# A change to a kernel

A Trainium2 kernel in raw Bass. Each change is traced through the code before it is run; then its result is given, and at the end why.

## The inputs

The reference program's inputs, by name, type and shape:

~~~text
x: float32 [1250, 768]
src: int32 [21250]
dst: int32 [21250]
edge_type_8: int32 [21250]
L0_gnn_W1: float32 [8, 768, 768]
L0_gnn_root1: float32 [768, 768]
L0_gnn_b1: float32 [768]
L0_gnn_W2: float32 [8, 768, 768]
L0_gnn_root2: float32 [768, 768]
L0_gnn_b2: float32 [768]
~~~

## The kernel

This version passes the check below. Parts that the changes do not touch are left out, as marked.

~~~python
import math
from contextlib import ExitStack
from itertools import islice
import concourse.bass as bass
from concourse import mybir
def rgcn_residual_layernorm(nc, x, src, dst, etype, w_all, b1, b2, out):
    f32, f32r, bf16, i32 = mybir.dt.float32, mybir.dt.float32r, mybir.dt.bfloat16, mybir.dt.int32
    f16 = mybir.dt.float16
    ALU, ACT, AX = mybir.AluOpType, mybir.ActivationFunctionType, mybir.AxisListType
    N, D = x.shape
    E = src.shape[0]
    Q = w_all.shape[0]
    R = Q // 2 - 1
    P = 128
    K = D // P
    HALF = D // 2
    T = -(-N // P)
    NT = -(-N // T)
    ROWS = [min(NT, N - t * NT) for t in range(T)]
    LOG_P = P.bit_length() - 1
    EP = max(p for p in range(1, P + 1) if E % p == 0)
    EJ = E // EP
    NB = R * T
    SEG = 2 * T
    MEAN_EDGES = NT * E / N / R
    FULL = int(MEAN_EDGES // P)
    OVER = 2
    BLOCKS = FULL + OVER
    assert FULL == 2 and R == 8
    DIV_SHIFT = 17
    DIV = -(-2 ** DIV_SHIFT // NT)
    assert all(d * DIV >> DIV_SHIFT == d // NT for d in range(N)) and N * DIV < 2 ** 24
# ... lines 33 to 37 left out
    TILES = [FULL] * (R - 1) + [FULL + OVER]
# ... lines 39 to 42 left out
    NSPLIT = 4
# ... lines 44 to 47 left out
    assert PLAIN % NSPLIT == 0 and all(n * T % NRAW == 0 for n in TILES)
    STEPS = 2 * T
    BANKS = 4
# ... lines 51 to 59 left out
    assert T % 2 == 0 and STEPS % BANKS == 0 and EJ % CJ == 0 and CHUNKS < STEPS and R == 8 and T == 10
    ctx = ExitStack()
    with ctx:
        def sb(name, shape, dt=f32):
            return ctx.enter_context(nc.sbuf_tensor(name, shape, dt))
        def sem(name):
            return ctx.enter_context(nc.semaphore(name))
        y = nc.dram_tensor("y", (R * N, D), f32).ap()
        inv_table = nc.dram_tensor("inv_table", (P * NB, 1), f32).ap()
        table = nc.dram_tensor("spill_table", (P * SPILL, 2), i32).ap()
        h_high = sb("h_high", [P, K, T * P], f32r)
        h_low = sb("h_low", [P, K, T * P], f32r)
        w_high = sb("w_high", [P, 2, K, HALF], f32r)
        w_low = sb("w_low", [P, 2, K, HALF], f32r)
        w_raw = sb("w_raw", [P, K, HALF])
        y_stage = sb("y_stage", [P, BANKS, HALF])
        bias = sb("bias", [P, D])
# ... lines 77 to 80 left out
        scale = sb("scale", [P, T * BLOCKS])
# ... lines 82 to 88 left out
        inv_count = sb("inv_count", [P, NB])
        identity = sb("identity", [P, P])
        column = sb("column", [P, P], bf16)
        column_i = sb("column_i", [P, P], i32)
        before = sb("before", [P, P], bf16)
        ones = sb("ones", [P, P], bf16)
        eps = sb("eps", [P, 1])
        stats = sb("stats", [P, 2, 2, 6])
        moments = sb("moments", [P, 2, 2])
        std = sb("std", [P, 2, 2])
        shift = sb("shift", [P, 2, 1])
# ... lines 100 to 109 left out
        top = nc.sbuf_base if isinstance(nc.sbuf_base, int) else nc.sbuf_base()
        region = sb("region", [P, (T + NRAW + 2 * NSPLIT + 2) * D + 2 * max(TILES) * P])
# ... lines 112 to 114 left out
        A0, G0, X0 = 0, T * D, (T + NRAW + 2 * NSPLIT) * D
        acc = at("acc", [P, T, D], f32, A0)
        raw = at("raw", [P, NRAW, D], f32, G0)
        g_high = at("g_high", [P, NSPLIT, D], f32r, G0 + NRAW * D)
        g_low = at("g_low", [P, NSPLIT, D], f32r, G0 + (NRAW + NSPLIT) * D)
        x_rows = at("x_rows", [P, 2, D], f32, X0)
        one_hot = at("one_hot", [P, 2, max(TILES), P], f32r, X0 + 2 * D)
        key_hot = at("key_hot", [EP, 2, CJ, NB], bf16, X0 + 2 * D)
        assert 2 * CJ * NB * 2 <= 2 * max(TILES) * P * 4
        is_key = at("is_key", [EP, NB, EJ], bf16, G0)
        assert NB * EJ * 2 <= (NRAW + 2 * NSPLIT) * D * 4
# ... lines 126 to 129 left out
        assert EF + 13 * EJ <= T * D
# ... lines 131 to 143 left out
        assert 2 * CJ * P * 2 <= 2 * D * 4
        prod = ctx.enter_context(nc.psum_tensor("prod", [P, BANKS, 512], f32))
        agg = ctx.enter_context(nc.psum_tensor("agg", [P, 2, 2, 512], f32))
        def block_sums(b):
            return (agg[:, 0, 1, 0:2 * NB], agg[:, 1, 0, 0:2 * NB], agg[:, 1, 1, 0:6 * T])[b]
        spread = agg[:, 1, 1, P:P + 3 * T]
        def turned(n, hh, t):
            return agg[:, t % 2 if n == 0 else 1, hh, 0:HALF]
# ... lines 152 to 154 left out
        relu_done = sem("relu_done")
# ... lines 156 to 188 left out
        y_stored = [sem(f"y_stored{s}") for s in range(BANKS)]
# ... lines 190 to 193 left out
        tile_used = sem("tile_used")
        bucket_added = sem("bucket_added")
        residual_loaded = [sem(f"residual_loaded{t}") for t in range(T)]
        x_biased = sem("x_biased")
        var_ready = sem("var_ready")
        std_ready = sem("std_ready")
        normed = sem("normed")
# ... lines 201 to 216 left out
        def behind(g):
            return LAYER * (g // R) + BEHIND[g % R] if isinstance(g, int) else PLAIN * (g - R) + LAYER
        def tiles(g):
            return TILES[g % R] if isinstance(g, int) else FULL
        def folded(g, b):
            return scaled(g) and b == tiles(g) - 1
        def scaled(g):
            return isinstance(g, int) and g % R == R - 1
        def first_of(g, t):
            return behind(g) + tiles(g) * t
        def tile_range(g, t):
            return range(tiles(g) * t, tiles(g) * (t + 1))
        PAIRED = LAYER
        def raw_slot(g, i):
            n = behind(g) + i if isinstance(g, int) else LAYER + i
# ... lines 232 to 235 left out
        def loads_before(g, i):
            if isinstance(g, int):
                return loads_of(raw_slot(g, i), behind(g) + i)
            return (g - R) * (PLAIN // NRAW) + loads_of(raw_slot(g, i), LAYER + i)
        def freed_by(g, i):
            if not isinstance(g, int):
                return behind(g) + i - NRAW + 1
            n = behind(g) + i
            return 1 + max([m for m in range(n) if (m % NWIDE if m < PAIRED else (m - PAIRED) % NRAW) == raw_slot(g, i)],
                           default=-1)
        def raw_rows(slot):
            return raw[:, slot, :] if slot < NRAW else x_rows[:, slot - NRAW, :]
# ... lines 248 to 251 left out
        def split_slot(g, i):
            return (i + (behind(g) if isinstance(g, int) else LAYER)) % NSPLIT
# ... lines 254 to 278 left out
        def last_pair(t):
            return (agg[:, 0, :, 0:HALF], prod[:, 0:2, 0:HALF], prod[:, 2:4, 0:HALF])[t % 3]
# ... lines 281 to 292 left out
        def bank_of(s):
            return s % BANKS
        block = ctx.enter_context(nc.Block())
        @block.sync
        def _(sp):
            def load_unit(q, h):
                u = unit(q, h)
                if not (isinstance(q, int) and u == 0):
# ... lines 301 to 304 left out
                m = of[q] if isinstance(q, int) else q
                w = w_all[bass.ds(m, 1), :, h * HALF:(h + 1) * HALF].rearrange("o (k p) n -> p (o k) n", p=P)
                sp.dma_start(w_raw[:], w).then_inc(w_loaded, 16)
            def store_y(yc, r, s):
                h, t = divmod(s, T)
                sp.wait_ge(y_staged, STEPS * yc + s + 1)
                for rows in parts_of(t):
                    sp.dma_start(y[bass.ds(r * N + t * NT + rows.start, rows.stop - rows.start),
                                   h * HALF:(h + 1) * HALF],
                                 y_stage[rows, s % BANKS, :]).then_inc(y_stored[s % BANKS], 16)
            def relation(q, yc, r):
                for s in range(STEPS):
                    store_y(yc, r, s)
                    if isinstance(q, int) and q == TABLE_END and s == 3:
                        sp.wait_ge(flags_counted, 1)
                        sp.dma_start(inv_table.rearrange("(p k) o -> p (k o)", p=P), inv_count[:])\
# ... lines 321 to 325 left out
            def load_x(t):
                if t >= 2:
                    sp.wait_ge(transposed, 2 * (t - 1))
                for rows in parts_of(t):
                    sp.dma_start(x_rows[rows, t % 2, :],
                                 x[t * NT + rows.start:t * NT + rows.stop, :]).then_inc(x_loaded[t % 2], 16)
            first = w_all[R:R + 1, :, 0:HALF].rearrange("o (k p) n -> p (o k) n", p=P)
# ... lines 333 to 343 left out
            for s in range(STEPS):
# ... lines 345 to 349 left out
                if s == 10:
                    sp.dma_start(bias[:], b1.rearrange("(o n) -> o n", o=1).to_broadcast([P, D]))\
# ... lines 352 to 358 left out
            for q in range(1, ROOT1):
                relation(q, q, q)
                if q == TABLE_END:
                    sp.wait_ge(bucket_added, 2 + T)
                    sp.dma_start(bias[:], b2.rearrange("(o n) -> o n", o=1).to_broadcast([P, D]))\
# ... lines 364 to 370 left out
            for t in range(T):
                sp.wait_ge(*((normed, t + 1) if t < T - 1 else (last_normed, 1)))
                for rows in parts_of(t):
                    sp.dma_start(out[t * NT + rows.start:t * NT + rows.stop, :], acc[rows, t, :])\
# ... lines 375 to 377 left out
        def _(pool):
            steps = [0]
            def link(ins):
                steps[0] += 1
                ins.then_inc(pool_step, 1)
                pool.wait_ge(pool_step, steps[0])
# ... lines 384 to 387 left out
            pool.memset(eps[:], EPS)
# ... lines 389 to 391 left out
            link(pool.memset(identity[:], 0.0))
            pool.affine_select(out=identity[:], in_=identity[:], compare_op=ALU.not_equal, fill=1.0, base=0,
# ... lines 394 to 400 left out
            def wait_y(layer, r):
                for s in range(BANKS):
                    pool.wait_ge(y_stored[s], 16 * PARTS * (STEPS // BANKS) * (stored_before(layer, r) + 1))
            def gather_tile(g, r, t, b, written):
# ... lines 405 to 408 left out
                pool.indirect_dma_start(raw_rows(slot), None, y[0:written * N, :],
                                        bass.IndirectOffsetOnAxis(
# ... lines 411 to 413 left out
            def load_scale(i):
                pool.indirect_dma_start(scale[:, i:i + 1], None, inv_table,
                                        bass.IndirectOffsetOnAxis(
                                            ap=scale_index[:].rearrange("p t b -> p (t b)")[:, i:i + 1], axis=0),
                                        bounds_check=inv_limit, oob_is_err=False).then_inc(scale_loaded, 16)
            def gather_relation(g, r, written=R, lookups=None):
                for t in range(T):
                    for b in range(tiles(g)):
# ... lines 422 to 424 left out
            def list_spilled():
                pool.wait_ge(table_cleared, 16)
                for j in range(EJ):
                    pool.indirect_dma_start(table, bass.IndirectOffsetOnAxis(ap=position[:, j:j + 1], axis=0),
# ... lines 429 to 434 left out
            def gather_spilled(layer, g):
                pool.wait_ge(positions_ready, 1)
                n = pool.value_load(spill_n[0:1, 0:1], min_val=0, max_val=SPILL)
                with pool.If(n > 0):
                    if layer == 0:
                        list_spilled()
                    pool.wait_ge(low_ready, NRAW + first_of(g, 0))
                    wait_y(layer, R - 1)
                    with pool.Fori(0, n) as i:
                        pool.wait_ge(spill_added[layer], NB * i + 1)
                        pool.tensor_copy(spill_index[:], spilled_edges[:, bass.ds(i, 1), 0])\
# ... lines 446 to 449 left out
                        pool.indirect_dma_start(raw[:, 0, :], None, y,
                                                bass.IndirectOffsetOnAxis(ap=spill_index[:], axis=0),
# ... lines 452 to 457 left out
            link(pool.memset(x_rows[:], 0.0))
# ... lines 459 to 465 left out
            gather_spilled(0, R - 1)
            wait_y(0, R - 1)
            gather_relation(R - 1, R - 1)
            def load_residual(t):
                pool.wait_ge(transposed, 2 * T + 2 * (t + 1))
                pool.dma_start(acc[0:ROWS[t], t, :], x[t * NT:t * NT + ROWS[t], :]).then_inc(residual_loaded[t], 16)
            pool.wait_ge(bias_loaded, 32)
            for t in range(T):
                load_residual(t)
# ... lines 475 to 481 stand in the diff
            gather_spilled(1, 2 * R - 1)
            wait_y(1, R - 1)
            gather_relation(2 * R - 1, R - 1)
        @block.scalar
        def _(act):
            def high_of_unit(q, h, steps=None):
                u = unit(q, h)
                act.wait_ge(w_loaded, 16 * (u + 1))
                if not (isinstance(q, int) and q == 0):
                    act.wait_ge(prod_done, T * (u - 1) if steps is None else steps)
                act.activation(w_high[:, h], w_raw[:], ACT.Copy).then_inc(w_high_ready, 1)
            def high_of_tile(g, i, column):
                slot = raw_slot(g, i)
                act.wait_ge(raw_loaded[slot], 16 * (loads_before(g, i) + 1))
                act.wait_ge(tile_used, behind(g) + i + 1)
                if scaled(g):
                    act.wait_ge(scale_loaded, 16 * T * BLOCKS)
                    act.activation(g_high[:, split_slot(g, i), :], raw_rows(slot), ACT.Copy, scale=scale[:, column:column + 1])\
                        .then_inc(high_ready, 1)
                else:
                    act.activation(g_high[:, split_slot(g, i), :], raw_rows(slot), ACT.Copy).then_inc(high_ready, 1)
            def bucket(g, t):
                for b, i in enumerate(tile_range(g, t)):
                    high_of_tile(g, i, tiles(g) * t + b)
            def high_of_turn(n, t):
# ... lines 507 to 523 stand in the diff
                    for what, g, _, t in actions(s):
                        if what == "sum":
                            bucket(g, t)
                    stage_y(yc, STEPS * q + s, s, bank_of(s))
                    for what, turn, _, t in actions(s):
                        if what == "turn":
                            high_of_turn(turn, t)
                    if s == 1:
                        high_of_unit(q, 1)
# ... lines 533 to 536 left out
            def high_spilled(layer, g):
                act.wait_ge(positions_ready, 1)
                n = act.value_load(spill_n[0:1, 0:1], min_val=0, max_val=SPILL)
                with act.If(n > 0):
                    act.wait_ge(tile_used, NSPLIT + first_of(g, 0))
                    with act.Fori(0, n) as i:
                        act.wait_ge(spill_loaded[layer], i * 16 + 16)
                        act.activation(g_high[:, 0, :], raw[:, 0, :], ACT.Copy).then_inc(spill_high[layer], 1)
                act.end_ifs()
            act.wait_ge(first_loaded, 16)
            act.activation(w_high[:, 0, 0:K // 2], w_raw[:, 0:K // 2], ACT.Copy).then_inc(first_high, 1)
            high_of_turn(0, 0)
            act.wait_ge(w_loaded, 16)
            act.activation(w_high[:, 0, K // 2:K], w_raw[:, K // 2:K], ACT.Copy).then_inc(w_high_ready, 1)
# ... lines 551 to 553 left out
            def copy_keys(c):
# ... lines 555 to 557 left out
                act.activation(key_hot[:, c % 2], is_key[:, :, c * CJ:(c + 1) * CJ].rearrange("p k j -> p j k"), ACT.Copy)\
# ... lines 559 to 569 left out
            def finish(layer):
# ... lines 571 to 574 left out
                for t in range(T):
                    if layer == 0 and t == T - 2:
                        high_of_unit(q + 1, 0, STEPS * q + FIRST_HALF)
                    if t + 1 < T:
                        bucket(g, t + 1)
                    if layer == 0:
                        relu(t)
                        if t:
                            high_of_turn(1, t - 1)
                    else:
                        deviation(t)
                        if t + 1 < T:
# ... lines 587 to 597 stand in the diff
                matrix(q, q, pair_of(q))
            matrix(ROOT1 - 1, ROOT1 - 1, one_relation(R - 2, None))
            finish(0)
            matrix(ROOT1 + 1, stored_before(1, 0), last_turns)
            with act.Fori(1, R) as r:
                matrix(r + ROOT1 + 1, stored_before(1, r), one_relation(r + R - 1, None))
            finish(1)
        @block.tensor
        def _(pe):
# ... lines 607 to 620 stand in the diff
            def unit_ready(q, h):
                pe.wait_ge(w_high_ready, unit(q, h) + 1)
                pe.wait_ge(w_low_ready, unit(q, h) + 1)
            def last_step(layer, s):
                h, t = last_part(s)
                q, stored = (ROOT1, ROOT2)[layer], STEPS * R * (layer + 1)
                if t == 0:
                    unit_ready(q, h)
                    pe.wait_ge(bucket_added, 2 + order_of(layer * R + R - 2, T - 2) + 1)
                elif t < 3:
                    pe.wait_ge(y_staged, stored - BANKS + 2 * (t - 1) + h + 1)
                elif h == 0:
                    pe.wait_ge(bucket_added, 2 + order_of(layer * R + R - 1, t - 3) + 1)
                product(q, h, t, last_pair(t)[:, h, :], open_ended=True).then_inc(prod_done, 1)
            def step(q, s, free):
# ... lines 636 to 640 left out
                product(q, h, t, prod[:, bank_of(s), 0:HALF]).then_inc(prod_done, 1)
            def bucket(g, t, onto=None):
                par = t % 2
                if onto is None:
                    pe.wait_ge(bucket_added, order_of(g, t) + 1)
                to = agg[:, par, :, 0:HALF] if onto is None else onto
                pe.wait_ge(one_hot_ready, order_of(g, t) + 1)
                for b, i in enumerate(tile_range(g, t)):
                    pe.wait_ge(low_ready, NRAW + behind(g) + i + 1)
# ... lines 650 to 656 stand in the diff
                    mm.then_inc(tile_used, 1)
            def last_bucket(g, t):
                pe.wait_ge(one_hot_ready, order_of(g, t) + 1)
                for c in range(2):
# ... lines 661 to 667 stand in the diff
                            mm.then_inc(tile_used, 1)
                    if not c:
                        mm.then_inc(half_summed, 1)
            def sum_rows():
                pe.wait_ge(rows_counted, 1)
                pe.matmul(agg[:, 1, 0, 0:NB], before[0:EP, :], small_bf[0:EP, 1, :], start=True, stop=True)\
                    .then_inc(rows_summed, 1)
            def sum_overs():
                pe.wait_ge(overs_counted, 1)
                pe.matmul(agg[:, 1, 0, 0:T], before[0:EP, :], small_bf[0:EP, 1, 0:T], start=True, stop=True)\
                    .then_inc(overs_summed, 1)
            def sum_flags():
                pe.wait_ge(flags_counted, 1)
                pe.matmul(agg[:, 1, 0, 0:1], before[0:EP, :], small_bf[0:EP, 2, 0:1], start=True, stop=True)
                pe.matmul(agg[:, 1, 1, 0:1], ones[0:EP, :], small_bf[0:EP, 2, 0:1], start=True, stop=True)\
                    .then_inc(flags_summed, 1)
            def sum_spilled(layer, g):
                pe.wait_ge(positions_ready, 1)
                n = pe.value_load(spill_n[0:1, 0:1], min_val=0, max_val=SPILL)
                with pe.If(n > 0):
                    pe.wait_ge(bucket_added, 2 + order_of(g, 0))
                    with pe.Fori(0, n) as i:
                        with pe.Fori(0, NB) as key:
                            pe.wait_ge(spill_low[layer], i + 1)
                            pe.wait_ge(spill_hot[layer], i * NB + key + 1)
                            for part in (g_high, g_low):
                                for c in range(2):
                                    mm = pe.matmul(agg[:, 1, c, 0:HALF], one_hot[:, 0, 0, :],
                                                   part[:, 0, c * HALF:(c + 1) * HALF],
                                                   start=part is g_high, stop=part is g_low, skip_group_check=True)
                            mm.then_inc(spill_summed[layer], 1)
                    pe.wait_ge(spill_added[layer], NB * n + 1)
                pe.end_ifs()
            def turn(n, t):
                if n == 0:
# ... lines 703 to 709 stand in the diff
                        pe.wait_ge(h_low_ready, u - (1 if n else 3))
                    elif n:
                        pe.wait_ge(bucket_added, 2 + order_of(R - 1, 0))
                    transpose_half(rows, hh, turned(n, hh, t))
            def staged(yc):
                def free(s):
                    if isinstance(yc, int) and yc == 0 and s < BANKS:
                        return []
                    return [(y_staged, STEPS * yc + s + 1 - BANKS)]
                return free
            def first_of_second(s):
                wait = [(bucket_added, 2 + order_of(R - 1, T - 3 + s // 2) + 1)] if s < BANKS else \
                    staged(stored_before(1, 0))(s)
                return wait + ([(h_low_ready, 2 * T + 2 * s + 2)] if s < T else [])
            def table_chunk(c):
                pe.wait_ge(hot_ready, c + 1)
                pe.wait_ge(keys_copied, c + 1)
                for j in range(CJ):
# ... lines 728 to 732 left out
                    mm = pe.matmul(agg[:, 0, 0, 0:NB], dst_hot[:, c % 2, j, :], key_hot[:, c % 2, j, :],
                                   start=first, stop=last)
                mm.then_inc(chunk_counted, 1)
# ... lines 736 to 758 left out
            def finish(layer):
                for s in range(STEPS):
                    last_step(layer, s)
                    for what, a, _, t in finishing(layer)(s):
                        if what == "turn":
                            turn(a, t)
                        else:
                            if (layer, t) == (1, T - 1):
                                last_bucket(a, t)
                            else:
                                bucket(a, t, last_pair(t))
# ... lines 770 to 773 left out
            pe.nop().then_inc(tile_used, NSPLIT)
            def warm(n):
                for i in range(n):
                    pe.transpose(prod[:, BANKS - 1, 0:P], identity[:], identity[:])
# ... lines 778 to 796 left out
        def _(dve):
            steps = [0]
            def link(ins):
                steps[0] += 1
                ins.then_inc(dve_step, 1)
                dve.wait_ge(dve_step, steps[0])
            def low_of_unit(u, h=None, part=slice(0, K)):
                dve.wait_ge(w_high_ready, u + 1)
                h = h if h is not None else u % 2
                ins = dve.tensor_tensor(w_low[:, h, part], w_raw[:, part], w_high[:, h, part].bitcast(f32),
                                        ALU.subtract)
                if part.stop == K:
# ... lines 809 to 817 stand in the diff
                par = t % 2
                if not isinstance(g, int):
                    dve.wait_ge(tile_used, NSPLIT + behind(g) + FULL * (t - 1))
                elif (g, t) != (0, 0):
                    dve.wait_ge(tile_used, NSPLIT + first_of(*one_before(g, t)))
                for b in range(tiles(g)):
                    ins = dve.tensor_scalar(one_hot[:, par, b, :], column[:],
                                            dst_local[:, bass.ds(column_of(r, t, b), 1)], None, ALU.is_equal)
                ins.then_inc(one_hot_ready, 1)
            def cut_low(g, t, first=0, stop=FULL + OVER):
                for b, i in list(enumerate(tile_range(g, t)))[first:stop]:
                    dve.wait_ge(high_ready, behind(g) + i + 1)
                    p, low = (P // 2, g_high) if folded(g, b) else (0, g_low)
                    rows, high = raw_rows(raw_slot(g, i))[p:P], g_high[p:P, split_slot(g, i), :].bitcast(f32)
                    if scaled(g):
                        at_scale = tiles(g) * t + b
                        ins = dve.scalar_tensor_tensor(low[p:P, split_slot(g, i), :], rows,
                                                       scale[p:P, at_scale:at_scale + 1], high,
                                                       ALU.mult, ALU.subtract)
                    else:
                        ins = dve.tensor_tensor(low[p:P, split_slot(g, i), :], rows, high, ALU.subtract)
                    ins.then_inc(low_ready, 1)
            def prepare(g, r, t):
# ... lines 841 to 855 stand in the diff
            def low_of_turn(n, t):
                for hh in range(2):
                    u = 2 * T * n + 2 * t + hh
                    low_of_half(u, t, turned(n, hh, t))
            def matrix(q, actions, low_at=((2, 0, K), (12, 0, K))):
                order = [a[1:] for s in range(STEPS) for a in actions(s) if a[0] == "sum"]
                ready = n = 0
                for s in range(STEPS):
                    for what, *a in actions(s):
# ... lines 865 to 877 left out
            def add_spilled(layer, g):
                n = dve.value_load(spill_n[0:1, 0:1], min_val=0, max_val=SPILL)
                def shift_and_sum(i, key):
                    dve.wait_ge(spill_shifted[layer], i * (NB + 1) + key + 1)
                    dve.tensor_scalar(one_hot[:, 0, 0, :], column[:], spill_gid[:], None,
# ... lines 883 to 887 left out
                with dve.If(n > 0):
                    dve.wait_ge(spill_listed, 16)
                    dve.wait_ge(tile_used, NSPLIT + first_of(g, 0))
                    added(g - 1, T - 1)
                    dve.nop().then_inc(spill_added[layer], 1)
                    with dve.Fori(0, n) as i:
                        dve.tensor_copy(spill_gid[:], spilled_edges[:, bass.ds(i, 1), 1])\
                            .then_inc(spill_shifted[layer], 1)
                        dve.wait_ge(spill_high[layer], i + 1)
                        dve.tensor_tensor(g_low[:, 0, :], raw[:, 0, :], g_high[:, 0, :].bitcast(f32),
                                          ALU.subtract).then_inc(spill_low[layer], 1)
# ... lines 899 to 907 stand in the diff
            for slot_x in range(2):
                dve.memset(x_rows[NT // 32 * 32:P, slot_x], 0.0).then_inc(x_cleared, 1)
            dve.wait_ge(consts_set, 1)
            link(dve.tensor_copy(column[:], column_i[:]))
            dve.tensor_copy(row_base[:], row_base_i[:])
            dve.tensor_copy(twice[:, 0:P // 2], identity[0:P // 2, 0:P // 2])
            dve.tensor_copy(twice[:, P // 2:P], identity[0:P // 2, 0:P // 2])
            link(dve.tensor_copy(slot[:], slot_i[:]))
            dve.wait_ge(first_high, 1)
# ... lines 917 to 929 left out
            link(dve.tensor_scalar(tile, dl, float(DIV), None, ALU.mult))
# ... lines 931 to 933 left out
            link(dve.scalar_tensor_tensor(key, etype_f, float(T), tile, ALU.mult, ALU.add))
# ... lines 935 to 963 left out
            link(dve.scalar_tensor_tensor(dl, tile, float(-NT), dl, ALU.mult, ALU.add))
# ... lines 965 to 979 left out
            link(dve.tensor_scalar(small[0:EP, 1, :], agg[0:EP, 1, 0, 0:NB], -1.0, None, ALU.add))
            for b in range(0, NB, SEG):
                link(dve.tensor_tensor_scan(ranks[:].rearrange("p b j -> p (b j)"),
                                            go_on[:].rearrange("p b j -> p (b j)"),
                                            is_key[:, b:b + SEG, :].rearrange("p b j -> p (b j)"),
                                            0.0, ALU.mult, ALU.add))
# ... lines 986 to 989 left out
                for c in range(SEG):
                    ins = dve.scalar_tensor_tensor(ranks[:, c, :], ranks[:, c, :], small[0:EP, 1, b + c:b + c + 1],
                                                   is_key[:, b + c, :], ALU.add, ALU.mult)
                link(ins)
# ... lines 994 to 997 left out
            link(dve.scalar_tensor_tensor(over_bf[:], tile, 1.0, spos, ALU.add, ALU.mult))
# ... lines 999 to 1002 left out
            link(dve.tensor_tensor_scan(ranks[:, 0:T, :].rearrange("p b j -> p (b j)"),
                                        go_on[:, 0:T, :].rearrange("p b j -> p (b j)"),
                                        is_over[:].rearrange("p b j -> p (b j)"), 0.0, ALU.mult, ALU.add))
            dve.wait_ge(overs_summed, 1)
            link(dve.tensor_scalar(small[0:EP, 2, 0:T], agg[0:EP, 1, 0, 0:T], -1.0, None, ALU.add))
            for c in range(T):
                ins = dve.scalar_tensor_tensor(ranks[:, c, :], ranks[:, c, :], small[0:EP, 2, c:c + 1],
                                               is_over[:, c, :], ALU.add, ALU.mult)
            link(ins)
            sum_ranks(place, T)
            low_of_unit(5)
            dve.tensor_scalar(gid, spos, -1.0, 1.0, ALU.mult, ALU.add)
            link(dve.scalar_tensor_tensor(row, rank, float(FULL * P), spos, ALU.is_ge, ALU.add))
            link(dve.tensor_tensor(gid, gid, rank, ALU.mult))
            link(dve.scalar_tensor_tensor(gid, row, float(P), gid, ALU.mult, ALU.add))
# ... lines 1018 to 1021 left out
            dve.scalar_tensor_tensor(at_slot, in_folded, float(-P), place, ALU.mult, ALU.add)
            link(dve.tensor_copy(over_bf[:], in_folded))
            plain, in_fold = over_parts
            link(dve.tensor_tensor(in_fold[:], is_over[:], over_bf[:].unsqueeze(1).to_broadcast([EP, T, EJ]), ALU.mult))
            link(dve.tensor_tensor(plain[:], is_over[:], in_fold[:], ALU.subtract))
            dve.wait_ge(transposed, 2 * T)
            for c in range(CHUNKS):
# ... lines 1029 to 1037 left out
                for n, part in enumerate(over_parts):
                    dve.tensor_tensor(keyed[:, c % 2, :, 3 * T * n:3 * T * (n + 1)].rearrange("p j (t n) -> p j t n", n=3),
                                      part[:, :, cut].rearrange("p t j -> p j t").unsqueeze(3)
                                      .to_broadcast([EP, CJ, T, 3]), values.to_broadcast([EP, CJ, T, 3]), ALU.mult)
                dve.tensor_tensor(keyed[:, c % 2, :, 6 * T:KEYED].rearrange("p j (k n) -> p j k n", n=2),
                                  is_key[:, :, cut].rearrange("p k j -> p j k").unsqueeze(3)
                                  .to_broadcast([EP, CJ, NB, 2]),
                                  values[:, :, :, 0:2].to_broadcast([EP, CJ, NB, 2]), ALU.mult)\
# ... lines 1046 to 1051 left out
            dve.scalar_tensor_tensor(row, etype_f, float(N), src_f, ALU.mult, ALU.add)
            dve.scalar_tensor_tensor(gid, key, float(P), dl, ALU.mult, ALU.add)
# ... lines 1054 to 1067 left out
            for n, (to_dst, to_index, sums) in enumerate(parts):
                if n == FULL + 1:
                    dve.wait_ge(folded_spread, 1)
                dve.tensor_scalar(to_index, sums[:, :, 0], 0.5, float(NOWHERE), ALU.is_lt, ALU.mult)
                ins = dve.tensor_scalar(to_dst, sums[:, :, 1], -1.0, None, ALU.add)
            link(ins)
            for to_dst, to_index, sums in parts:
                ins = dve.scalar_tensor_tensor(to_index, sums[:, :, 0], -1.0, to_index, ALU.add, ALU.add)
            link(ins)
            for b in range(FULL):
                dve.tensor_tensor(main(bucket_index, b), main(index_f, b), row_base[:], ALU.add)
            for b in range(OVER):
                ins = dve.scalar_tensor_tensor(over(bucket_index, b), triples[b][:, :, 2], float(N), over(index_f, b),
                                               ALU.mult, ALU.add)
            link(ins)
            dve.nop().then_inc(indexed, 1)
            dve.nop().then_inc(low_ready, NRAW)
            link(dve.tensor_scalar(inv_count[:], agg[:, 0, 0, 0:NB], 1.0, None, ALU.max))
            link(dve.reciprocal(inv_count[:], inv_count[:]))
            at_scale = small[:, 0, 0:T * BLOCKS].rearrange("p (t b) -> p t b", b=BLOCKS)
            for b in range(FULL):
                ins = dve.scalar_tensor_tensor(at_scale[:, :, b], main(dst_local, b)[:, NB - T:NB], float(NB),
                                               column[:, NB - T:NB], ALU.mult, ALU.add)
            for b in range(OVER):
                ins = dve.scalar_tensor_tensor(at_scale[:, :, FULL + b], triples[b][:, :, 2], float(T),
                                               column[:, 0:T], ALU.mult, ALU.add)
            link(ins)
            for b in range(OVER):
                ins = dve.scalar_tensor_tensor(at_scale[:, :, FULL + b], over(dst_local, b), float(NB),
                                               at_scale[:, :, FULL + b], ALU.mult, ALU.add)
            link(ins)
# ... lines 1099 to 1101 left out
            dve.tensor_scalar(small[0:EP, 2, 0:1], agg[0:EP, 1, 0, 0:1], -1.0, None, ALU.add)
            link(dve.tensor_scalar(small[:, 3, 0:1], agg[:, 1, 1, 0:1], float(P - 1), None, ALU.add))
# ... lines 1104 to 1114 left out
            link(dve.scalar_tensor_tensor(spos, tile, float(SPILL), dl, ALU.mult, ALU.add))
            link(dve.scalar_tensor_tensor(spos, spos, float(-NOWHERE), flag, ALU.add, ALU.mult))
# ... lines 1117 to 1120 left out
            def finish(layer):
# ... lines 1122 to 1126 left out
                for t in range(T):
# ... lines 1128 to 1135 left out
                    if t + 1 < T:
                        cut_low(g, t + 1, 1)
                    if layer:
                        moments_of(t)
                    if t + 2 < T:
                        mark(g, R - 1, t + 2)
                    if layer and t + 1 < T:
                        scale_of(t)
                    elif layer == 0 and t:
# ... lines 1145 to 1152 stand in the diff
                for c in range(2):
# ... lines 1154 to 1168 stand in the diff
            matrix(ROOT1 - 1, one_relation(R - 2, R - 2), low_at=((5, 0, K), (12, 0, K)))
            finish(0)
            matrix(ROOT1 + 1, last_turns)
            dve.wait_ge(x_biased, T)
            with dve.Fori(1, R) as r:
                matrix(r + ROOT1 + 1, one_relation(r + R - 1, r - 1), low_at=((5, 0, K), (12, 0, K)))
# ... lines 1175 to 1182 stand in the diff
    import concourse.bacc as bacc
    from concourse.bass_utils import run_bass_kernel_spmd
    W1, W2 = np.asarray(L0_gnn_W1), np.asarray(L0_gnn_W2)
    half = W1.shape[0] // 2
    w_all = np.concatenate([W1[1:half + 1], np.asarray(L0_gnn_root1)[None], W1[half + 1:], W1[:1],
                            np.asarray(L0_gnn_root2)[None], W2[1:], W2[:1]])
    arrays = {"x": x, "src": src, "dst": dst, "etype": edge_type_8, "w_all": w_all, "b1": L0_gnn_b1, "b2": L0_gnn_b2}
    arrays = {f"in_{k}": np.ascontiguousarray(v) for k, v in arrays.items()}
    nc = bacc.Bacc("TRN2", target_bir_lowering=False, num_devices=1)
# ... lines 1192 to 1197 left out
~~~

## The check

Each version is built for the chip and then run in the instruction-level simulator with its race detector on. The run must end, and the outputs must be finite and agree with the reference within bounds. A version can fail by a data race, a semaphore race, a deadlock, NaN or inf, wrong values, a read of memory that it has not written, or a refusal by the build. The simulator fills memory that was never written with NaN and refuses most reads of bytes that still belong to an earlier tile.

## Change 1, to the kernel above

~~~diff
--- before.py
+++ after.py
@@ -475,7 +475,7 @@
             for t in range(T):
                 pool.wait_ge(residual_loaded[t], 16)
                 pool.wait_ge(h_low_ready, 4 * T)
-                pool.tensor_tensor(acc[:, t, :], acc[:, t, :], bias[:], ALU.add).then_inc(x_biased, 1)
+                pool.tensor_tensor(acc[0:NT, t, :], acc[0:NT, t, :], bias[0:NT], ALU.add).then_inc(x_biased, 1)
             for r in range(R - 1):
                 wait_y(1, r)
                 gather_relation(r + R, r)
@@ -507,17 +507,17 @@
                 for hh in range(2):
                     u = 2 * T * n + 2 * t + hh
                     act.wait_ge(transposed, u + 1)
-                    act.activation(h_high[:, 3 * hh:3 * hh + 3, t * P:(t + 1) * P],
-                                   turned(n, hh, t).rearrange("p (k n) -> p k n", n=P), ACT.Copy)\
+                    act.activation(h_high[:, 3 * hh:3 * hh + 3, t * P:t * P + NT],
+                                   turned(n, hh, t).rearrange("p (k n) -> p k n", n=P)[:, :, 0:NT], ACT.Copy)\
                         .then_inc(h_high_ready, 1)
             def relu(t):
                 act.wait_ge(bucket_added, 2 + order_of(R - 1, t) + 1)
-                act.activation(acc[:, t, :], acc[:, t, :], ACT.Relu).then_inc(relu_done, 1)
+                act.activation(acc[0:NT, t, :], acc[0:NT, t, :], ACT.Relu).then_inc(relu_done, 1)
             def stage_y(yc, k, s, bank):
                 act.wait_ge(prod_done, k + 1)
                 if not (isinstance(yc, int) and yc == 0 and s < BANKS):
                     act.wait_ge(y_stored[s % BANKS], 16 * PARTS * ((STEPS // BANKS) * yc + s // BANKS))
-                act.activation(y_stage[:, s % BANKS, :], prod[:, bank, 0:HALF], ACT.Copy)\
+                act.activation(y_stage[0:NT, s % BANKS, :], prod[0:NT, bank, 0:HALF], ACT.Copy)\
                     .then_inc(y_staged, 1)
             def matrix(q, yc, actions=lambda s: [], after=None):
                 for s in range(STEPS):
@@ -587,11 +587,11 @@
                             norm(t)
             def deviation(t):
                 act.wait_ge(var_ready, t + 1)
-                act.activation(std[:, t % 2, 0:1], moments[:, t % 2, 1:2], ACT.Sqrt, bias=eps[:]).then_inc(std_ready, 1)
+                act.activation(std[0:NT, t % 2, 0:1], moments[0:NT, t % 2, 1:2], ACT.Sqrt, bias=eps[0:NT]).then_inc(std_ready, 1)
             def norm(t):
                 act.wait_ge(norm_ready, t + 1)
-                act.activation(acc[:, t, :], acc[:, t, :], ACT.Identity, bias=shift[:, t % 2, :],
-                               scale=std[:, t % 2, 1:2]).then_inc(normed, 1)
+                act.activation(acc[0:NT, t, :], acc[0:NT, t, :], ACT.Identity, bias=shift[0:NT, t % 2, :],
+                               scale=std[0:NT, t % 2, 1:2]).then_inc(normed, 1)
             matrix(2, 2, after=copied_ahead(2))
             matrix(3, 3, after=copied_ahead(3))
             for q in range(TABLE_END, ROOT1 - 1):
@@ -607,14 +607,14 @@
             def transpose_half(rows, hh, bank):
                 for k in range(3):
                     c = 3 * hh + k
-                    mm = pe.transpose(bank[:, k * P:(k + 1) * P], rows[:, c * P:(c + 1) * P], identity[:])
+                    mm = pe.transpose(bank[:, k * P:k * P + NT], rows[0:NT, c * P:(c + 1) * P], identity[0:NT, 0:NT])
                 mm.then_inc(transposed, 1)
             def product(q, h, t, to, open_ended=False):
                 n = K * 3
                 for k in range(K):
                     for left, right in ((h_high, w_high), (h_high, w_low), (h_low, w_high)):
                         n -= 1
-                        mm = pe.matmul(to, left[:, k, t * P:(t + 1) * P], right[:, h, k, :],
+                        mm = pe.matmul(to[0:NT], left[:, k, t * P:t * P + NT], right[:, h, k, :],
                                        start=(k == 0 and left is h_high and right is w_high),
                                        stop=(n == 0 and not open_ended), skip_group_check=open_ended)
                 return mm
@@ -650,7 +650,7 @@
                     parts = (g_high,) if folded(g, b) else (g_high, g_low)
                     for part in parts:
                         for c in range(2):
-                            mm = pe.matmul(to[:, c, :], one_hot[:, par, b, :],
+                            mm = pe.matmul(to[0:NT, c, :], one_hot[:, par, b, 0:NT],
                                            part[:, split_slot(g, i), c * HALF:(c + 1) * HALF],
                                            start=(onto is None and b == 0 and part is g_high),
                                            stop=(b == tiles(g) - 1 and part is parts[-1]), skip_group_check=True)
@@ -661,7 +661,7 @@
                     for b, i in enumerate(tile_range(g, t)):
                         pe.wait_ge(low_ready, NRAW + behind(g) + i + 1)
                         for part in (g_high,) if folded(g, b) else (g_high, g_low):
-                            mm = pe.matmul(last_pair(t)[:, c, :], one_hot[:, t % 2, b, :],
+                            mm = pe.matmul(last_pair(t)[0:NT, c, :], one_hot[:, t % 2, b, 0:NT],
                                            part[:, split_slot(g, i), c * HALF:(c + 1) * HALF],
                                            start=False, stop=b == tiles(g) - 1, skip_group_check=True)
                         if c:
@@ -703,7 +703,7 @@
                     pe.wait_ge(x_loaded[t % 2], 16 * PARTS * (t // 2 + 1))
                 else:
                     pe.wait_ge(relu_done, t + 1)
-                rows = x_rows[:, t % 2, :] if n == 0 else acc[:, t, :]
+                rows = x_rows[:, t % 2, :] if n == 0 else acc[0:NT, t, :]
                 for hh in range(2):
                     u = 2 * T * n + 2 * t + hh
                     if t >= (1 if n else 2):
@@ -809,9 +809,9 @@
                     ins.then_inc(w_low_ready, 1)
             def low_of_half(u, t, psum):
                 k = 3 * (u % 2)
-                psum = psum.rearrange("p (k n) -> p k n", n=P)
-                high = h_high[:, k:k + 3, t * P:(t + 1) * P].bitcast(f32)
-                low = h_low[:, k:k + 3, t * P:(t + 1) * P]
+                psum = psum.rearrange("p (k n) -> p k n", n=P)[:, :, 0:NT]
+                high = h_high[:, k:k + 3, t * P:t * P + NT].bitcast(f32)
+                low = h_low[:, k:k + 3, t * P:t * P + NT]
                 dve.wait_ge(h_high_ready, u + 1)
                 dve.tensor_tensor(low, psum, high, ALU.subtract).then_inc(h_low_ready, 1)
             def mark(g, r, t):
@@ -841,15 +841,14 @@
                 mark(g, r, t)
                 cut_low(g, t)
             def add(g, r, t):
-                used = first_of(g, t) if isinstance(g, int) else behind(g) + tiles(g) * t
-                dve.wait_ge(tile_used, NSPLIT + used + tiles(g))
-                a = acc[:, t, :].rearrange("p (c n) -> p c n", c=2)
+                dve.wait_ge(tile_used, NSPLIT + first_of(g, t) + tiles(g))
+                a = acc[0:NT, t, :].rearrange("p (c n) -> p c n", c=2)
                 if scaled(g):
-                    ins = dve.tensor_tensor(a, last_pair(t), a, ALU.add)
+                    ins = dve.tensor_tensor(a, last_pair(t)[0:NT], a, ALU.add)
                 else:
-                    onto = bias[:].rearrange("p (c n) -> p c n", c=2) if isinstance(g, int) and g == 0 else a
-                    ins = dve.scalar_tensor_tensor(a, agg[:, t % 2, :, 0:HALF], inv_count[:, bass.ds(r * T + t, 1)],
-                                                   onto, ALU.mult, ALU.add)
+                    onto = bias[0:NT].rearrange("p (c n) -> p c n", c=2) if isinstance(g, int) and g == 0 else a
+                    ins = dve.scalar_tensor_tensor(a, agg[0:NT, t % 2, :, 0:HALF],
+                                                   inv_count[0:NT, bass.ds(r * T + t, 1)], onto, ALU.mult, ALU.add)
                 ins.then_inc(bucket_added, 1)
             def added(g, t):
                 dve.wait_ge(bucket_added, 2 + order_of(g, t) + 1)
@@ -899,9 +898,9 @@
                         with dve.Fori(0, R) as r:
                             for t in range(T):
                                 shift_and_sum(i, r * T + t)
-                                a = acc[:, t, :].rearrange("p (c n) -> p c n", c=2)
-                                dve.scalar_tensor_tensor(a, agg[:, 1, :, 0:HALF],
-                                                         inv_count[:, bass.ds(r * T + t, 1)], a,
+                                a = acc[0:NT, t, :].rearrange("p (c n) -> p c n", c=2)
+                                dve.scalar_tensor_tensor(a, agg[0:NT, 1, :, 0:HALF],
+                                                         inv_count[0:NT, bass.ds(r * T + t, 1)], a,
                                                          ALU.mult, ALU.add).then_inc(spill_added[layer], 1)
                                 dve.wait_ge(spill_added[layer], i * NB + r * T + t + 2)
                 dve.end_ifs()
@@ -1145,8 +1144,8 @@
                         low_of_turn(1, t - 1)
             def scale_of(t):
                 dve.wait_ge(std_ready, t + 1)
-                link(dve.reciprocal(std[:, t % 2, 1:2], std[:, t % 2, 0:1]))
-                dve.tensor_scalar(shift[:, t % 2, :], moments[:, t % 2, 0:1], std[:, t % 2, 1:2], -1.0,
+                link(dve.reciprocal(std[0:NT, t % 2, 1:2], std[0:NT, t % 2, 0:1]))
+                dve.tensor_scalar(shift[0:NT, t % 2, :], moments[0:NT, t % 2, 0:1], std[0:NT, t % 2, 1:2], -1.0,
                                   ALU.mult, ALU.mult).then_inc(norm_ready, 1)
             def last_moments(g, t):
                 dve.wait_ge(half_summed, 1)
@@ -1154,15 +1153,15 @@
                     half = slice(c * HALF, (c + 1) * HALF)
                     if c:
                         dve.wait_ge(tile_used, NSPLIT + first_of(g, t) + tiles(g))
-                    link(dve.tensor_tensor(acc[:, t, half], last_pair(t)[:, c, :], acc[:, t, half], ALU.add))
-                    ins = dve.bn_stats(stats[:, t % 2, c, :], acc[:, t, half])
+                    link(dve.tensor_tensor(acc[0:NT, t, half], last_pair(t)[0:NT, c, :], acc[0:NT, t, half], ALU.add))
+                    ins = dve.bn_stats(stats[0:NT, t % 2, c, :], acc[0:NT, t, half])
                 link(ins)
-                dve.bn_aggr(moments[:, t % 2, :], stats[:, t % 2].rearrange("p c s -> p (c s)")).then_inc(var_ready, 1)
+                dve.bn_aggr(moments[0:NT, t % 2, :], stats[0:NT, t % 2].rearrange("p c s -> p (c s)")).then_inc(var_ready, 1)
             def moments_of(t):
                 dve.wait_ge(bucket_added, 2 + T * (2 * R - 1) + t + 1)
-                dve.bn_stats(stats[:, t % 2, 0, :], acc[:, t, 0:HALF])
-                link(dve.bn_stats(stats[:, t % 2, 1, :], acc[:, t, HALF:D]))
-                dve.bn_aggr(moments[:, t % 2, :], stats[:, t % 2].rearrange("p c s -> p (c s)")).then_inc(var_ready, 1)
+                dve.bn_stats(stats[0:NT, t % 2, 0, :], acc[0:NT, t, 0:HALF])
+                link(dve.bn_stats(stats[0:NT, t % 2, 1, :], acc[0:NT, t, HALF:D]))
+                dve.bn_aggr(moments[0:NT, t % 2, :], stats[0:NT, t % 2].rearrange("p c s -> p (c s)")).then_inc(var_ready, 1)
             in_parts = ((4, 0, K // 2), (7, K // 2, K), (13, 0, K // 2), (16, K // 2, K))
             for q in range(TABLE_END, ROOT1 - 1):
                 matrix(q, pair_of(q), low_at=in_parts)
@@ -1175,8 +1174,8 @@
             finish(1)
             end = (T - 1) % 2
             dve.wait_ge(std_ready, T)
-            link(dve.reciprocal(std[:, end, 1:2], std[:, end, 0:1]))
-            dve.tensor_scalar(acc[:, T - 1, :], acc[:, T - 1, :], moments[:, end, 0:1], std[:, end, 1:2],
+            link(dve.reciprocal(std[0:NT, end, 1:2], std[0:NT, end, 0:1]))
+            dve.tensor_scalar(acc[0:NT, T - 1, :], acc[0:NT, T - 1, :], moments[0:NT, end, 0:1], std[0:NT, end, 1:2],
                               ALU.subtract, ALU.mult).then_inc(last_normed, 1)
 def kernel(x, src, dst, edge_type_8, L0_gnn_W1, L0_gnn_root1, L0_gnn_b1, L0_gnn_W2, L0_gnn_root2, L0_gnn_b2):
     import numpy as np
~~~

### Trace

1. The hunks, in order.
- Pool bias add: `acc`, `bias` cut to partitions 0:NT.
- `high_of_turn`: `h_high` columns `t*P : t*P+NT`, source columns 0:NT of each 128-column block of `agg`.
- `relu`: `acc` 0:NT.
- `stage_y`: `y_stage` and `prod` 0:NT.
- `deviation`, `norm`: `std`, `moments`, `eps`, `acc`, `shift` 0:NT.
- `transpose_half`: output columns, input partitions and identity cut to NT.
- `product`: output partitions 0:NT, stationary columns NT.
- `bucket`, `last_bucket`: output partitions 0:NT, `one_hot` columns 0:NT.
- `turn`: `acc` rows 0:NT.
- `low_of_half`: `psum`, `h_high`, `h_low` cut to NT columns.
- `add`: 0:NT everywhere, and one expression for the `tile_used` threshold.
- `add_spilled`, `scale_of`, `last_moments`, `moments_of`, the tail: 0:NT.
No semaphore, increment count, bank or slot changes.

2. The size of NT. `T == 10` with `T = -(-N // P)` puts N in 1153..1280, so `NT = -(-N // T)` is 116..128. Every cut starts at partition 0 and spans at least 116 partitions, so it touches the same four quadrants as before. `ROWS[t] = min(NT, N - t*NT)` never exceeds NT. A useful row therefore never lies at or above NT.

3. Pool bias add. `load_residual` writes `acc[0:ROWS[t], t, :]` and adds 16 to `residual_loaded[t]`; the add waits for 16. For the last t, rows ROWS[9]..NT-1 may not be written by the DMA. Were they written at all? `add` for layer 0 writes `acc[0:NT, t, :]` and `relu` rewrites those rows, so they are finite if the sums are. The Pool operands are all SBUF. The reader in the next layer is `add` over 0:NT, exactly the range written. Closed.

4. First transposes. `turn(0, 0)` waits for `x_loaded[0] >= 16*PARTS` and takes `rows = x_rows[:, 0, :]`, which `transpose_half` slices to `rows[0:NT, c*P:(c+1)*P]`: shape [NT, 128]. Identity is [NT, NT], output `bank[:, k*P : k*P+NT]` is [128, NT]. The Trainium skill page on TensorE gives `out = in.T @ identity`: [128, NT] times [NT, NT] is [128, NT]. Shapes agree. Contraction over NT partitions drops only zero terms. With k = 2 the output ends at 256+NT ≤ 384 = HALF, inside the bank. The data are fp32, so the pairing of 2-byte transpose elements does not arise. Rows between ROWS[9] and NT in `x_rows` still exist: they hold cleared zeros or rows of tile 7.
For n = 1, `rows = acc[0:NT, t, :]` and the second `[0:NT]` is the identity slice. `relu` writes the same rows before `relu_done`. `affine_select` still builds the whole identity, so its upper-left corner is an identity.

5. The gap left in PSUM and in `h_high`. Columns NT..127 of each block are no longer written by the transposes. Does anything read them? `high_of_turn` rearranges [128, 384] to [128, 3, 128] and slices `[:, :, 0:NT]`. `low_of_half` does the same, and receives `turned(n, hh, t)` still 384 wide, so the rearrange with n=P divides. Output [128, 3, NT] matches `h_high[:, 3*hh:3*hh+3, t*P:t*P+NT]` for ACT and `k:k+3` for DVE with k = 3*(u%2); u = 2Tn+2t+hh, so u%2 = hh. Matching.
The only printed reader of `h_high` and `h_low` is `product`, with `left[:, k, t*P:t*P+NT]`. For t = 0 columns 0..NT-1, for t = 5 640..640+NT-1, for t = 9 1152..1152+NT-1: each exactly a written run. The NaN filler in the gaps is never fetched.

6. `product`. Stationary [128, NT], moving `right[:, h, k, :]` [128, 384], output `to[0:NT]` [NT, 384]. Destinations are `prod[:, bank, 0:HALF]` and `last_pair(t)[:, h, :]`, both with partitions as dim 0, so `to[0:NT]` cuts the right axis. The moving count is still 384 and the bank still holds it. Could an odd NT upset a float32r stationary operand? The Trainium skill does not state a parity rule for the columns; its PSUM page mentions float32r matmuls only as forcing col_grp, with bits following the written quadrants. All four quadrants are written either way. No printed line shows a refusal.

7. Accumulation onto open groups. `last_step` opens `last_pair(t)` through `product(..., open_ended=True)`: start on k = 0 of high/high, partitions 0:NT. `bucket(a, t, last_pair(t))` continues with `start=False` on `to[0:NT, c, :]`, and `last_bucket` on `last_pair(t)[0:NT, c, :]`. Same partitions and columns, 384 of each bank. The PSUM page says bits are set on all 32 partitions of a written quadrant: would a later wider accumulation add to stale data above NT? Every start=False matmul printed on these open groups is now cut to NT, so none exists. The spill matmuls keep 128 rows in `agg[:, 1, c, 0:HALF]`, but begin with `start=part is g_high`, self-contained. Closed.

8. The one-hot stationary. `mark` writes `one_hot[:, par, b, :]` all 128 columns; `bucket` reads 0:NT. `dst_local` is the destination minus its tile base, `dl = tile*(-NT) + dl`, so valid values are 0..NT-1. No edge's contribution lies in the dropped columns.

9. `stage_y` and the store. ACT writes `y_stage[0:NT, s%4, :]` from `prod[0:NT, bank, 0:384]`. SP stores `y_stage[rows, ...]` for `rows in parts_of(t)`; that definition is left out, but its use against `y[r*N + t*NT + rows.start ...]` and `x_rows[rows]` shows row ranges of a tile. For t = 9 they end at ROWS[9] ≤ NT if the stores cover tiles. The y rows gathered later are unchanged. ACT still waits for `prod_done >= k+1`, and steps 4 and 19 still wait for the slot's stores: same thresholds.

10. `add`. The old count for a symbolic g was `behind(g) + tiles(g)*t`; `first_of` returns precisely that for both kinds. For g = 0, t = 0: 0, wait NSPLIT + 2 = 6. For a symbolic g, t = 5: PLAIN*(g-R)+LAYER+10, plus 2. For g = R-1, t = 9: behind + 36, plus 4. The threshold is unaltered.
Shapes: `acc[0:NT, t, :]` as [NT, 2, 384]; `agg[0:NT, t%2, :, 0:HALF]` [NT, 2, 384]; `inv_count[0:NT, ds(...)]` [NT, 1]; bias rearranged the same; `last_pair(t)[0:NT]` [NT, 2, 384] in all three choices of t%3. One PSUM tensor input each, and the SBUF inputs all start in quadrant 0, so the VectorE page's hang and the PSUM page's two-PSUM case do not arise.

11. Rows NT..127 of `acc`. They hold scratch or NaN since `acc` aliases `region`. Readers printed: `relu` 0:NT, `turn` 0:NT, Pool add 0:NT, spill add 0:NT, `bn_stats` 0:NT in both functions, `norm` 0:NT, final tensor_scalar 0:NT, store `acc[rows, t, :]`. None reads above NT.

12. Layer norm chain. `bn_stats` writes `stats[0:NT, t%2, c, :]`; `bn_aggr` reads `stats[:, t%2]` rearranged over 128 in the old code and `stats[0:NT, t%2]` now, giving [NT, 12] to `moments[0:NT, t%2, :]`. `deviation` reads `moments[0:NT, ..., 1:2]` with `eps[0:NT]`; `scale_of` reads std column 0, writes column 1 and `shift`, all 0:NT; `norm` takes both at [NT, 1]. The last tile uses end = 1: `moments[0:NT, 1, ...]` and `std[0:NT, 1, ...]`, written at t = 9. The `link` waits between dependent DVE instructions stay where they were.

13. Ordering. Each access is a subset of its earlier footprint, except that none is moved or enlarged, and no wait goes away. Here the subsets form no new conflicting pair. The main hazard class is reading something no longer written, treated in steps 5, 9, 11 and 12. Lines 571 to 574, 865 to 877 and 1128 to 1135 are left out; the verdict does not lean on them.

14. Weighing. The riskiest new access is the stationary read of `h_high`/`h_low`, whose tile columns above NT are now unwritten; `left[:, k, t * P:t * P + NT]` closes it. The accumulation ranges on `last_pair` agree too. A small residue remains for a builder rule on odd sizes. The forecast is a pass.

Verdict before the run: it passes the check (chance of passing: 88 in 100).

### Result

The version passed the check. It also gave the right result on a Trainium2 chip.

## Why change 1 passed

A near version read memory that it had not written, or went out of bounds:

~~~text
RuntimeError: Attempt to read data for sbuf tensor acc_49 (id: 47) accessed memory that's potentially conflicting with
  - slot_i_60 (line 114, 
~~~

From that version to this one (the hunks that bear on the fault; 4 others are left out):

~~~diff
--- before.py
+++ after.py
@@ -476,5 +476,5 @@
                 pool.wait_ge(residual_loaded[t], 16)
                 pool.wait_ge(h_low_ready, 4 * T)
-                pool.tensor_tensor(acc[:, t, :], acc[:, t, :], bias[:], ALU.add).then_inc(x_biased, 1)
+                pool.tensor_tensor(acc[0:NT, t, :], acc[0:NT, t, :], bias[0:NT], ALU.add).then_inc(x_biased, 1)
             for r in range(R - 1):
                 wait_y(1, r)
@@ -508,10 +508,10 @@
                     u = 2 * T * n + 2 * t + hh
                     act.wait_ge(transposed, u + 1)
-                    act.activation(h_high[:, 3 * hh:3 * hh + 3, t * P:(t + 1) * P],
-                                   turned(n, hh, t).rearrange("p (k n) -> p k n", n=P), ACT.Copy)\
+                    act.activation(h_high[:, 3 * hh:3 * hh + 3, t * P:t * P + NT],
+                                   turned(n, hh, t).rearrange("p (k n) -> p k n", n=P)[:, :, 0:NT], ACT.Copy)\
                         .then_inc(h_high_ready, 1)
             def relu(t):
                 act.wait_ge(bucket_added, 2 + order_of(R - 1, t) + 1)
-                act.activation(acc[:, t, :], acc[:, t, :], ACT.Relu).then_inc(relu_done, 1)
+                act.activation(acc[0:NT, t, :], acc[0:NT, t, :], ACT.Relu).then_inc(relu_done, 1)
             def stage_y(yc, k, s, bank):
                 act.wait_ge(prod_done, k + 1)
@@ -588,9 +588,9 @@
             def deviation(t):
                 act.wait_ge(var_ready, t + 1)
-                act.activation(std[:, t % 2, 0:1], moments[:, t % 2, 1:2], ACT.Sqrt, bias=eps[:]).then_inc(std_ready, 1)
+                act.activation(std[0:NT, t % 2, 0:1], moments[0:NT, t % 2, 1:2], ACT.Sqrt, bias=eps[0:NT]).then_inc(std_ready, 1)
             def norm(t):
                 act.wait_ge(norm_ready, t + 1)
-                act.activation(acc[:, t, :], acc[:, t, :], ACT.Identity, bias=shift[:, t % 2, :],
-                               scale=std[:, t % 2, 1:2]).then_inc(normed, 1)
+                act.activation(acc[0:NT, t, :], acc[0:NT, t, :], ACT.Identity, bias=shift[0:NT, t % 2, :],
+                               scale=std[0:NT, t % 2, 1:2]).then_inc(normed, 1)
             matrix(2, 2, after=copied_ahead(2))
             matrix(3, 3, after=copied_ahead(3))
@@ -899,7 +899,7 @@
                             for t in range(T):
                                 shift_and_sum(i, r * T + t)
-                                a = acc[:, t, :].rearrange("p (c n) -> p c n", c=2)
-                                dve.scalar_tensor_tensor(a, agg[:, 1, :, 0:HALF],
-                                                         inv_count[:, bass.ds(r * T + t, 1)], a,
+                                a = acc[0:NT, t, :].rearrange("p (c n) -> p c n", c=2)
+                                dve.scalar_tensor_tensor(a, agg[0:NT, 1, :, 0:HALF],
+                                                         inv_count[0:NT, bass.ds(r * T + t, 1)], a,
                                                          ALU.mult, ALU.add).then_inc(spill_added[layer], 1)
                                 dve.wait_ge(spill_added[layer], i * NB + r * T + t + 2)
@@ -1155,12 +1155,12 @@
                         dve.wait_ge(tile_used, NSPLIT + first_of(g, t) + tiles(g))
                     link(dve.tensor_tensor(acc[0:NT, t, half], last_pair(t)[0:NT, c, :], acc[0:NT, t, half], ALU.add))
-                    ins = dve.bn_stats(stats[:, t % 2, c, :], acc[:, t, half])
+                    ins = dve.bn_stats(stats[0:NT, t % 2, c, :], acc[0:NT, t, half])
                 link(ins)
-                dve.bn_aggr(moments[:, t % 2, :], stats[:, t % 2].rearrange("p c s -> p (c s)")).then_inc(var_ready, 1)
+                dve.bn_aggr(moments[0:NT, t % 2, :], stats[0:NT, t % 2].rearrange("p c s -> p (c s)")).then_inc(var_ready, 1)
             def moments_of(t):
                 dve.wait_ge(bucket_added, 2 + T * (2 * R - 1) + t + 1)
-                dve.bn_stats(stats[:, t % 2, 0, :], acc[:, t, 0:HALF])
-                link(dve.bn_stats(stats[:, t % 2, 1, :], acc[:, t, HALF:D]))
-                dve.bn_aggr(moments[:, t % 2, :], stats[:, t % 2].rearrange("p c s -> p (c s)")).then_inc(var_ready, 1)
+                dve.bn_stats(stats[0:NT, t % 2, 0, :], acc[0:NT, t, 0:HALF])
+                link(dve.bn_stats(stats[0:NT, t % 2, 1, :], acc[0:NT, t, HALF:D]))
+                dve.bn_aggr(moments[0:NT, t % 2, :], stats[0:NT, t % 2].rearrange("p c s -> p (c s)")).then_inc(var_ready, 1)
             in_parts = ((4, 0, K // 2), (7, K // 2, K), (13, 0, K // 2), (16, K // 2, K))
             for q in range(TABLE_END, ROOT1 - 1):
@@ -1175,6 +1175,6 @@
             end = (T - 1) % 2
             dve.wait_ge(std_ready, T)
-            link(dve.reciprocal(std[:, end, 1:2], std[:, end, 0:1]))
-            dve.tensor_scalar(acc[:, T - 1, :], acc[:, T - 1, :], moments[:, end, 0:1], std[:, end, 1:2],
+            link(dve.reciprocal(std[0:NT, end, 1:2], std[0:NT, end, 0:1]))
+            dve.tensor_scalar(acc[0:NT, T - 1, :], acc[0:NT, T - 1, :], moments[0:NT, end, 0:1], std[0:NT, end, 1:2],
                               ALU.subtract, ALU.mult).then_inc(last_normed, 1)
 def kernel(x, src, dst, edge_type_8, L0_gnn_W1, L0_gnn_root1, L0_gnn_b1, L0_gnn_W2, L0_gnn_root2, L0_gnn_b2):
~~~

The likeliest place to break was `acc`, which lies over scratch in `region`. In `add`, `a = acc[0:NT, t, :].rearrange("p (c n) -> p c n", c=2)` writes only rows 0 to NT-1, so rows from NT up still belong to whatever used those bytes before. Every printed reader that the simulator does not exempt must stop at NT too. The first unconditional one outside `add` is `act.activation(acc[0:NT, t, :], acc[0:NT, t, :], ACT.Relu)`.

The near version had the short write (its `add` is not printed, but the hunk that cuts the spill add starts at line 899 on both sides, which fits an `add` already shortened by one line, and the context line in `last_moments` is already cut to 0:NT) but kept `act.activation(acc[:, t, :], acc[:, t, :], ACT.Relu)`, the spill add on `acc[:, t, :]`, the Pool add, `norm`, `bn_stats` and the final subtraction at full height. Its message reports a read of `acc_49` over bytes of `slot_i_60`, which fits that mismatch. The message does not name the reading instruction. It is likely `relu`, or the spill add if the run has spilled edges.

In the kernel before the change, `add` for g = 0 wrote all 128 rows of `acc` from `bias` and the sums, and that protected the full-height reads. The deciding rule, that most reads may not touch bytes still owned by another tensor, comes from the check and the message. Which rows are written comes from the code.

The trace in hindsight. The forecast was right. Step 11 decided it: it saw that `acc` rows above NT hold scratch and checked the readers, though its list leaves out the reads in `add` and the first addition in `last_moments`, both also 0:NT. One statement in step 5 is false: "The only printed reader of `h_high` and `h_low` is `product`". `low_of_half` also reads `h_high`, through `h_high[:, k:k + 3, t * P:t * P + NT].bitcast(f32)`; that range is fully written, so the finding stands. Step 4 is also wrong that for n = 1 "the second `[0:NT]` is the identity slice": it is the slice `rows[0:NT, c * P:(c + 1) * P]` in `transpose_half`, which repeats the cut already made in `turn` and changes nothing. Step 14 ranked the `h_high`/`h_low` gap first, while the near run failed on `acc`. Step 9 rested partly on the left-out `parts_of`. The result settles the doubts about narrower float32r stationary operands for the NT that was run.

To carry over. When the writes of a buffer that aliases scratch are cut to fewer partitions, list every reader of that buffer on every engine, in-place operands and conditional paths included, and check that each stops at the same row.
